# A change to a kernel

A Trainium2 kernel in raw Bass. Each change is traced through the code before it is run; then its result is given, and at the end why.

## The inputs

From the reference program:

~~~python
kernel_name = 'mk_gnn_ffn_d2_gnn_r32_637e79'
~~~

The reference program's inputs, by name, type and shape:

~~~text
x: float32 [3125, 256]
src: int32 [53125]
dst: int32 [53125]
L0_gnn_W: float32 [256, 256]
L0_gnn_att_src: float32 [4, 64]
L0_gnn_att_dst: float32 [4, 64]
L0_gnn_bias: float32 [256]
L0_ffn_W_gat: float32 [256, 16]
L0_ffn_att_src: float32 [4, 4]
L0_ffn_att_dst: float32 [4, 4]
L0_ffn_b_gat: float32 [16]
L0_ffn_ln_gamma: float32 [16]
L0_ffn_ln_beta: float32 [16]
L0_ffn_W1: float32 [4, 256, 512]
L0_ffn_b1: float32 [4, 512]
L0_ffn_W2: float32 [4, 512, 256]
L0_ffn_b2: float32 [4, 256]
L0_ffn_edge_index: int32 [2, 32768]
L1_gnn_W_in: float32 [256, 256]
L1_gnn_b_in: float32 [256]
L1_gnn_W_agg: float32 [3, 256, 256]
L1_gnn_W_self: float32 [3, 256, 256]
L1_gnn_b_hid: float32 [3, 256]
L1_gnn_W_out: float32 [256, 256]
L1_gnn_b_out: float32 [256]
L1_ffn_router_w: float32 [8, 256]
L1_ffn_w1: float32 [8, 256, 256]
L1_ffn_b1: float32 [8, 256]
L1_ffn_w2: float32 [8, 256, 256]
L1_ffn_b2: float32 [8, 256]
~~~

## The kernel

This version passes the check below. Parts that the changes do not touch are left out, as marked.

~~~python
import numpy as np
import concourse.bass as bass
from concourse import mybir
from contextlib import ExitStack, contextmanager
FP32 = mybir.dt.float32
F32R = mybir.dt.float32r
FP16 = mybir.dt.float16
BF16 = mybir.dt.bfloat16
I32 = mybir.dt.int32
ALU = mybir.AluOpType
ACT = mybir.ActivationFunctionType
AX = mybir.AxisListType.X
RMAX = bass.bass_isa.ReduceOp.max
N, D = 3125, 256
P, T = 125, 25
G, J = 5, 5
HEADS = 4
# ... lines 18 to 21 left out
CW = 458
NG = 7
CC = CW * NG
KQ = 5
SPREAD = 112
TILES = 4
CHUNKS = 7
CROWS = 128 * T
CS = CROWS * 512
# ... lines 31 to 37 left out
ROUND = 12582912.0
LANES = 128 * T
HALF = LANES // 2
ZW = 1792
NY, NX = 5, 8
NY2 = 3
SLOT = 5 * 500
RA0 = 3136
PRE = 6
BLOCKS, SLICES, KEPT = 7, 7 * 16, 19
RING2, NHID, NBUF = 4, 3, 6
PARTS = (slice(0, 8), slice(8, 20), slice(20, 25))
def tiles_of(c):
    return min(TILES, T - TILES * c)
# ... lines 52 to 57 stand in the diff
    return [g for g, l in enumerate(LAST_OF) if n == (l if l in ends else l + 1)]
def upto(n, per):
    return sum(per(k) for k in range(n))
class Chain:
# ... lines 62 to 72 left out
    def loop(self, turns, per):
        base, k = self.base, self.k
        with self.eng.Fori(0, turns) as i:
            self.base, self.k = base + (i * per + k), 0
            yield i
            assert self.k == per, (self.k, per)
        self.base, self.k = base, k + turns * per
def build_model(nc, x, src, dst, gat_W, gat_as, gat_ad, gat_b, rt_W, rt_as, rt_ad, rt_b, rt_gamma, rt_beta,
# ... lines 81 to 83 left out
    with ctx:
        def sb(name, shape, dt=FP32):
            return ctx.enter_context(nc.sbuf_tensor(name, shape, dt))
        def shared(name, floats, *groups):
            def bytes_of(sh, dt):
                return -(-(2 if dt in (FP16, BF16) else 4) * int(np.prod(sh[1:])) // 32) * 32
            size = -(-4 * floats // 32) * 32
            with nc.sbuf_tensor(name, [128, size // 4], FP32) as first:
                pass
            out = [first]
            for n, group in enumerate(groups):
                stack = ctx if n == len(groups) - 1 else ExitStack()
                out.append([stack.enter_context(nc.sbuf_tensor(k, sh, dt)) for k, sh, dt in group])
                rest = size - sum(bytes_of(sh, dt) for _, sh, dt in group)
                assert rest >= 0, (name, n, rest)
                if rest:
                    stack.enter_context(nc.sbuf_tensor(f"{name}_rest{n}", [128, rest // 4], FP32))
                if stack is not ctx:
                    stack.close()
            return out
        def sem(name):
            return ctx.enter_context(nc.semaphore(name))
        def dram(name, shape, dt=FP32):
            return nc.dram_tensor(name, shape, dt).ap()
        cells1 = dram("cells1", [ACELLS + 128 * 4 * ROWS1, 1], FP16)
# ... lines 109 to 114 stand in the diff
        virt_d = dram("virt_d", [32, HEADS * 260 + HEADS])
        virt2_d = dram("virt2_d", [SLOTS2, 192], BF16)
        virt2s_d = dram("virt2s_d", [SLOTS2, HEADS])
        y_d = dram("y_d", [KEPT, P, TILES * D])
        RA = sb("RA", [128, (RA0 + 12800) // 2])
        X = RA[0:P, RA0 // 2:RA0 // 2 + T * D].rearrange("p (t d) -> p t d", d=D)
# ... lines 121 to 124 left out
        at = 0
        def below(n):
# ... lines 127 to 129 left out
            return RA[:, at - n:at]
        s16 = below(3 * T * 16)[0:P].rearrange("p (k t c) -> p k t c", k=3, t=T)
# ... lines 132 to 138 stand in the diff
             ("V2", [128, T, HEADS, 32], BF16), ("V2a", [128, T, 64], BF16), ("tab2", [P, T, 24], FP32),
             ("onehot2", [128, T, 16], BF16), ("onehot2f", [128, T, 16], FP32), ("virt2", [16, 192], BF16), ("virt2s", [16, HEADS], FP32)],
            [("XT_b", [128, 2, CC], FP32), ("FW_b", [128, 8192], FP32), ("ybuf_a", [P, 4, TILES, D], FP32), ("gap_a", [128, RING2 * SLOT // 2 - 4 * TILES * D], FP32), ("hid_b", [128, NHID, 500], FP32), ("ystage_b", [P, 2, 512], FP32),
             ("ybuf_b", [P, 2, TILES, D], FP32), ("gap_b", [128, 952], FP32), ("diagt", [P, TILES, P], FP32)],
# ... lines 143 to 165 stand in the diff
        strip = sb("strip", [128, 2, HALF], FP16)
        columns_f = sb("columns_f", [32, CW])
        event_j = sb("event_j", [128, 32])
        event_i = sb("event_i", [32, 2])
        idx2 = sb("idx2", [128, 2, 128], I32)
        val2 = sb("val2", [128, 2, 128], FP16)
        W16 = sb("W16", [128, 2, 16])
        Wr = sb("Wr", [128, 2, 8])
        row_b = sb("row_b", [P, D])
        row16 = sb("row16", [P, 5, 16])
        b1_T = sb("b1_T", [128, 16])
        bin_T = sb("bin_T", [128, 2])
        bhid_T = sb("bhid_T", [128, 3, 2])
        ident = sb("ident", [128, 128])
        ident16 = sb("ident16", [128, 128], FP16)
        ones = sb("ones", [128, 128])
        lower = sb("lower", [128, 128])
# ... lines 183 to 187 left out
        ends_i = sb("ends_i", [128, 8], I32)
# ... lines 189 to 200 left out
        ln = sb("ln", [P, 8, T])
        small = sb("small", [P, 10, T, HEADS])
        below_s = sb("below_s", [128, T, HEADS])
        amax = sb("amax", [P, 2, HEADS])
        uv = sb("uv", [P, T, 8])
        gates = sb("gates", [P, T, 8])
        plus_s = sb("plus_s", [128, T, HEADS])
# ... lines 208 to 249 left out
        before, behind = take(128), take(128)
# ... lines 251 to 258 left out
        plain = SC[0:P, 5160:5160 + TILES * 20].rearrange("p (t c) -> p t c", c=20)
        rows_T2 = SC[0:HEADS * T, 5100:5100 + P]
# ... lines 261 to 266 stand in the diff
        y_last = ystage.rearrange("p a (e n) -> p (a e) n", e=2)
        b2_of = (RA[0:P, 1200:1200 + D], AM[0:P, 5768:5768 + D], AM[0:P, 5768 + D:5768 + 2 * D],
# ... lines 269 to 271 left out
        bank = [ctx.enter_context(nc.psum_tensor(f"bank{k}", [128, 512], FP32)) for k in range(8)]
# ... lines 273 to 279 left out
        ld_f1 = sem("ld_f1")
        z_row = sem("z_row")
# ... lines 282 to 294 left out
        NORM = [{k: sem(f"{k}_{i}") for k in names} for i, names in enumerate((("tr", "xT", "h", "hev"), ("xn", "tr", "xT", "h", "hev"), ("xn", "tr", "xT"), ("xn", "tr", "xT", "h", "hev")))]
        top_in = sem("top_in")
        top_mm = sem("top_mm")
# ... lines 298 to 314 left out
        scat = [sem(f"scat{k}") for k in range(3)]
        landed1 = sem("landed1")
        landed2 = sem("landed2")
        strip_in = [sem(f"strip_in{k}") for k in range(2)]
        strip_out = [sem(f"strip_out{k}") for k in range(2)]
        ld_a = [sem(f"ld_a{k}") for k in range(6)]
        ld_last = sem("ld_last")
        ld_row = [sem(f"ld_row{k}") for k in range(3)]
# ... lines 323 to 351 left out
        E1_ = {k: sem(f"{k}_e1") for k in ("up", "act", "dn", "acc", "gates", "gates_T", "bias", "added")}
        dev_rdy = sem("dev_rdy")
# ... lines 354 to 360 left out
        pre_acc = sem("pre_acc")
        gate1_rdy = sem("gate1_rdy")
# ... lines 363 to 369 left out
        w1_split = sem("w1_split")
        x_lo = sem("x_lo")
# ... lines 372 to 379 left out
        o_mm = sem("o_mm")
        o_acc = sem("o_acc")
        all_done = sem("all_done")
# ... lines 383 to 395 stand in the diff
        def free(n, j):
            return n + (2 if j == 0 else 1)
# ... lines 398 to 404 left out
        def ring2_of(c, s):
            at = (5 * c + s // 5) % RING2 * SLOT + (s % 5) * 500
# ... lines 407 to 410 left out
        FIRST, SECOND = 6, 8
        def units_at(g):
            done = lambda n: FIRST + SECOND + n - n // 6
# ... lines 414 to 419 left out
        sums_upto = lambda k: upto(k, lambda i: tiles_of(i // 4))
# ... lines 421 to 428 left out
        def _(sp):
            def spread(to, of, landed):
                sp.dma_start(to[0:SPREAD], of[0:SPREAD]).then_inc(landed, 16)
                sp.dma_start(to[SPREAD:P], of[SPREAD:P]).then_inc(landed, 16)
# ... lines 433 to 502 left out
            def arrived(c):
                sp.wait_ge(landed1, sp.value_load(needed1[0:1, c:c + 1], min_val=1, max_val=ROWS1))
# ... lines 505 to 516 left out
            for m in range(3):
                load_row(m)
# ... lines 519 to 524 stand in the diff
                    store_x1(c - 1)
# ... lines 526 to 611 left out
            sp.wait_ge(pre_st, 64 * KEPT)
# ... lines 613 to 615 left out
            for k in range(KEPT):
                if k >= NBUF:
# ... lines 618 to 625 stand in the diff
            def stream(q, g):
# ... lines 627 to 633 stand in the diff
            with sp.Fori(0, 3) as l:
                sp.wait_ge(gn_mm, l * NG + 1)
                sp.dma_start(Wself, gn_Wself[bass.ds(l, 1), :, :].rearrange("o (k p) n -> p (o k) n", p=128)).then_inc(ld_wself, 16)
                with sp.Fori(0, NG) as g:
                    stream(l * NG + g, g)
# ... lines 639 to 650 stand in the diff
            pool.memset(e_dst, 0).then_inc(idx_mem, 1)
            pool.memset(zsrc, 0.0).then_inc(idx_mem, 1)
            pool.memset(ident[:, :], 0.0).then_inc(consts, 1)
            pool.memset(ones[:, :], 1.0).then_inc(consts, 1)
# ... lines 655 to 657 left out
            pool.memset(below_s[:, :, :], 0.0).then_inc(consts, 1)
# ... lines 659 to 713 left out
            pool.memset(RD[:, :], 1.0).then_inc(rd_set, 1)
            N2 = NORM[2]
            for i, part in enumerate(PARTS[0:2]):
                pool.wait_ge(dev_rdy, i + 1)
                for n in range(part.start, part.stop):
                    if n >= J:
                        pool.wait_ge(N2["tr"], n - J + 1)
                    pool.tensor_scalar(xn_s[:, n % J, :], X[:, n, :], ln[:, 0, n:n + 1], ln[:, 5, n:n + 1], ALU.subtract, ALU.mult).then_inc(N2["xn"], 1)
# ... lines 722 to 740 stand in the diff
            pe.wait_ge(consts, 15)
# ... lines 742 to 746 left out
            def top_columns(n):
                pe.wait_ge(top_in, 2 * n + 1)
                pe.transpose(bank[4][0:HEADS, 0:P], amax[:, 0, :], ident[0:P, 0:P]).then_inc(top_mm, 1)
            def top_rows(n):
                pe.wait_ge(top_in, 2 * n + 2)
                mm(bank[5][0:P, 0:HEADS], ones[0:HEADS, 0:P], amax[0:HEADS, 1, :], start=True, stop=True).then_inc(top_mm, 1)
# ... lines 753 to 866 left out
                pe.sem_inc(s["tr"], 5)
# ... lines 868 to 1053 left out
            N3 = NORM[3]
# ... lines 1055 to 1059 left out
            def turn_x(n):
                pe.wait_ge(N3["xn"], n + 1)
                if n:
                    pe.wait_ge(N3["xT"], n)
                for k in range(2):
                    last = pe.transpose(bank[6][:, k * P:(k + 1) * P], xn_s[:, n % J, k * 128:(k + 1) * 128], ident[0:P, 0:P])
                last.then_inc(N3["tr"], 1)
            def scores_of(n):
                pe.wait_ge(N3["xT"], n + 1)
                if n:
                    pe.wait_ge(N3["hev"], n)
                for k in range(2):
                    last = mm(bank[7][0:P, 0:8], xT_s[:, n % 2, k, :], Wr[:, k, :], start=k == 0, stop=k == 1)
                last.then_inc(N3["h"], 1)
            for t in range(T):
                out_product(t)
                if 9 <= t < 9 + J + 1:
                    if t > 9:
# ... lines 1078 to 1148 stand in the diff
            in_x = x.rearrange("(p t) d -> p t d", t=T)
            act.wait_ge(ld_edges, 96)
            act.wait_ge(ld_edges2, 32)
            for a, b in ((0, SPREAD), (SPREAD, P)):
                act.dma_start(X[a:b], in_x[a:b]).then_inc(ld_x, 16)
# ... lines 1154 to 1158 left out
            fn(ln[:, 1, :], ln[:, 0, :], ACT.Copy, scale=-1.0 / D).then_inc(sums0, 1)
            act.wait_ge(sums0, 2)
            def evacuate(n):
                s = NORM[0]
                act.wait_ge(s["tr"], n + 1)
# ... lines 1164 to 1166 left out
            def take_h(n):
                s = NORM[0]
                got = bank[2 + n % 2][0:P, 0:264]
# ... lines 1170 to 1190 left out
                act.sem_inc(s["xT"], 2)
                if store:
                    act.sem_inc(s["hev"], 2)
# ... lines 1194 to 1396 left out
            def widen(q, t):
# ... lines 1398 to 1405 left out
                fn(turn32[:, t % KQ, :], piece[t // KQ][:, t % KQ, :], ACT.Copy).then_inc(t32_rdy, 1)
            with act.Fori(0, 3) as l:
                for t in range(KQ):
                    widen(l * NG, t)
                for t in range(T):
                    act.wait_ge(z_mm, l * T + (t + 1))
                    fn(Z_hi[:, t, :], bank[t % 2][0:P, 0:D], ACT.Copy).then_inc(z_hi, 1)
                with act.Fori(0, NG - 1) as g:
                    for t in range(KQ, T):
                        widen(l * NG + g, t)
                    for t in range(KQ):
# ... lines 1417 to 1452 stand in the diff
                copy_x(n)
                take_scores(n - 1)
# ... lines 1455 to 1490 stand in the diff
            tt, ts, stt = dve.tensor_tensor, dve.tensor_scalar, dve.scalar_tensor_tensor
            requests = served = 0
            def cast(shape, a, axis):
                return a.unsqueeze(axis).to_broadcast(shape)
# ... lines 1495 to 2141 left out
            with step.loop(3, NG * 7 + 1) as l:
# ... lines 2143 to 2146 left out
                with step.loop(NG, 7) as g:
# ... lines 2148 to 2162 left out
                    dve.sem_inc(ag_read, 1)
# ... lines 2164 to 2171 left out
            dve.sem_inc(o_acc, 2)
            dve.wait_ge(bout_in, 1)
            N3 = NORM[3]
            def take_out(t):
                dve.wait_ge(o_mm, t + 1)
                tt(X[:, t, :], bank[t % 2][0:P, 0:D], X[:, t, :], ALU.add).then_inc(o_acc, 1)
            def stats_out(t):
# ... lines 2179 to 2190 stand in the diff
                over = cast([P, nt, 8], top, 2)
                if part == 0:
                    step(dve.tensor_reduce(top, g8, AX, ALU.max))
                    tt(g8, g8, over, ALU.subtract).then_inc(f_in, 1)
                elif part == 1:
                    dve.wait_ge(f_out, count)
                    step(dve.tensor_reduce(top, g8, AX, ALU.add))
                    step(dve.reciprocal(top, top))
                elif part == 2:
                    step(tt(g8, g8, over, ALU.mult))
                elif part == 3:
                    top_two(g8, 8, uv[:, tiles, :])
                elif part == 4:
                    step(tt(g8, g8, uv[:, tiles, :], ALU.mult))
                elif part == 5:
                    step(dve.tensor_reduce(top, g8, AX, ALU.add))
                    step(ts(top, top, 1e-12, None, ALU.max))
                    step(dve.reciprocal(top, top))
                elif part == 6:
                    step(tt(g8, g8, over, ALU.mult))
                    dve.sem_inc(gate1_rdy, 1)
            first, others = slice(0, J), slice(J, T)
# ... lines 2213 to 2229 left out
            step(stats_out(T - 1))
            variance(others)
# ... lines 2232 to 2281 stand in the diff
        "L1_gnn_W_self", "L1_gnn_b_hid", "L1_gnn_W_out", "L1_gnn_b_out", "L1_ffn_router_w", "L1_ffn_w1",
        "L1_ffn_b1", "L1_ffn_w2", "L1_ffn_b2"]
# ... lines 2284 to 2301 left out
~~~

## The check

Each version is built for the chip and then run in the instruction-level simulator with its race detector on. The run must end, and the outputs must be finite and agree with the reference within bounds. A version can fail by a data race, a semaphore race, a deadlock, NaN or inf, wrong values, a read of memory that it has not written, or a refusal by the build. The simulator fills memory that was never written with NaN and refuses most reads of bytes that still belong to an earlier tile.

## Change 1, to the kernel above

~~~diff
--- before.py
+++ after.py
@@ -52,6 +52,10 @@
 def order_of(c):
     first = TILES * c // 5
     return [5 * ((first + i) % 5) + j for i in range(5) for j in range(5)]
+PAIRED = T - J
+SLOTS = (2 * PAIRED * P + 8 * 127) // 128
+WS = 2 * D + 2 * D + 2 + D
+XRING, YRING, WRING, GRING = 5, 3, 3, 8
 LAST_OF = [min(T - 1, (CW * g + CW - 1) // 128) for g in range(NG)]
 def chunks_behind(n):
     ends = [p.stop - 1 for p in PARTS]
@@ -109,6 +113,8 @@
         cells2 = dram("cells2", [ACELLS + 128 * 2 * 128, 1], FP16)
         cells_t = dram("cells_t", [128, T, CC], FP16)
         zeros = dram("zeros", [128, ZW])
+        xs_d = dram("xs_d", [7 * 128 * ZW // D, D])
+        ys_d = dram("ys_d", [SLOTS * 128, D])
         row_d1 = dram("row_d1", [HEADS * T, P])
         row_d2 = dram("row_d2", [HEADS * T, P])
         x1 = dram("x1", [P, T, D])
@@ -132,7 +138,7 @@
         at = 0
         Win = Wout = below(2 * D).rearrange("p (k n) -> p k n", k=2)
         Wself = below(2 * D).rearrange("p (k n) -> p k n", k=2)
-        VR, (V,), (_, FW, ring2, hid, ystage, V2, V2a, tab2, onehot2, onehot2f, virt2, virt2s), (_, _, ybuf_a, _, _, _, ybuf_b, _, diagt), (XT, *piece, turn32, Z_lo, Wagg, over_j, over_i, over, over_rest), (XT_hi, FW1, W1_hi, W1_lo, hh1_all, b2_1) = shared(
+        VR, (V,), (_, FW, ring2, hid, ystage, V2, V2a, tab2, onehot2, onehot2f, virt2, virt2s), (_, _, ybuf_a, _, _, _, ybuf_b, _, diagt), (XT, *piece, turn32, Z_lo, Wagg, over_j, over_i, over, over_rest), (xn_all, _, FWA, W1_hi, W1_lo, b2_1, gates1_T), (_, _, yg) = shared(
             "VR", T * 1040,
             [("V", [128, T, HEADS, 260], F32R)],
             [("XT_a", [128, 2, CC], FP32), ("FW", [128, 8192], FP32), ("ring2", [128, RING2 * SLOT], FP16), ("hid", [128, NHID, 500], FP32), ("ystage", [P, 2, 512], FP32),
@@ -143,23 +149,24 @@
             [("XT", [128, 2, CC], FP32)] + [(f"piece{k}", [128, KQ, CW], FP16) for k in range(KQ)]
             + [("turn32", [128, KQ, CW], F32R), ("Z_lo", [P, T, D], F32R), ("Wagg", [128, 3, 2, D], FP32), ("over_j", [128, T, 32], F32R),
                ("over_i", [32, CW], BF16), ("over", [32, 3, D], BF16), ("over_rest", [32, D], FP32)],
-            [("XT_hi", [128, 2, CC], F32R), ("FW1", [128, 8192], FP32), ("W1_hi", [128, 8 * 2 * D], F32R),
-             ("W1_lo", [128, 8 * 2 * D], F32R), ("hh1_all", [128, 4 * J * P], FP32), ("b2_1", [8, D], FP32)])
-        AM, (am, a32), (am2, side, RT), (ylate,), (Z_hi,), (XT_lo,) = shared(
+            [("xn_all", [P, T, D], FP32), ("xn_rest", [128, 2 * CC - T * D], FP32), ("FWA", [128, 8, WS], FP32), ("W1_hi", [128, 8 * 2 * D], F32R),
+             ("W1_lo", [128, 8 * 2 * D], F32R), ("b2_1", [8, D], FP32), ("gates1_T", [8, J, P], FP32)],
+            [("xn_b", [128, 2 * CC], FP32), ("FWA_b", [128, 8, WS], FP32), ("yg", [P, GRING, 2, D], FP32)])
+        AM, (am, a32), (am2, side, RT), (ylate,), (Z_hi,), (XT_hi, XT_lo, hh1_all, xsl) = shared(
             "AM", 6500,
             [("am", [128, NY, 500], F32R), ("a32", [128, NX, 500], F32R)],
             [("am2", [128, NY2, HEADS, 500], FP16), ("side", [128, 2, HEADS, 500], FP16), ("RT", [P, TILES, 192], FP32)],
             [("ylate", [P, 5, TILES * D], FP32)],
             [("Z_hi", [P, T, D], F32R)],
-            [("XT_lo", [128, 2, CC], F32R)])
-        SC, (_, onehot1), (row1, Eh, EA, O, XC), (row2, R0, R1), (RD, scaled), (_, gates1_T), (_, xn_s, xT_s) = shared(
+            [("XT_hi", [128, 2, 640], F32R), ("XT_lo", [128, 2, 640], F32R), ("hh1_all", [128, 4 * J * P], FP32), ("xsl", [128, XRING, D], FP32)])
+        SC, (_, onehot1), (row1, Eh, EA, O, XC), (row2, R0, R1), (RD, scaled), (wring, _, ysl), (_, xn_s, xT_s) = shared(
             "SC", 5980,
             [("SC_early", [128, 4136], FP32), ("onehot1", [128, T, 32], F32R)],
             [("row1", [128, 3, 500], FP32), ("Eh", [P, 2, TILES, 4, 65], FP32), ("EA", [P, TILES, 2, 2, 65], FP32),
              ("O", [P, TILES, 65], FP32), ("XC", [P, TILES, D], FP32)],
             [("row2", [128, 2, HEADS, 500], FP32), ("R0", [128, 500], FP32), ("R1", [64, 500], FP32)],
             [("RD", [128, CC], FP32), ("scaled", [128, 2, CW], FP32)],
-            [("SC_rank", [128, 2 * T * 64], FP32), ("gates1_T", [8, J, P], FP32)],
+            [("wring", [128, WRING, WS], FP32), ("SC_gap", [128, 4050 - WRING * WS], FP32), ("ysl", [128, YRING, D], FP32)],
             [("SC_low", [128, 4050], FP32), ("xn_s", [P, J, D], FP32), ("xT_s", [128, 2, 2, P], FP32)])
         idx1 = sb("idx1", [128, 4, ROWS1], I32)
         val1 = sb("val1", [128, 4, ROWS1], FP16)
@@ -261,6 +268,15 @@
         rows2_of = SC[0:P, 5400:5400 + HEADS * T]
         hb = AM[0:P, 0:T * 260].rearrange("p (t h c) -> p t h c", h=HEADS, c=65)
         pos2 = RA[:, 4000:4000 + W2]
+        hT = RA[:, 512:1024].rearrange("p (s m n) -> p s m n", s=2, m=2)
+        xTs = RA[:, 1024:1536].rearrange("p (s k n) -> p s k n", s=2, k=2)
+        first_of, second_of, work, ranks, sums_a, sums_b = (
+            small.rearrange("p a t h -> p (a t h)")[:, 8 * PAIRED * k:8 * PAIRED * (k + 1)].rearrange("p (t e) -> p t e", e=8) for k in range(6))
+        mass, mass2 = (below_s[0:P].rearrange("p t h -> p (t h)")[:, PAIRED * k:PAIRED * (k + 1)] for k in range(2))
+        fulls, ends_a, ends_b, backs = (plus_s[0:P].rearrange("p t h -> p (t h)")[:, 8 * k:8 * k + 8] for k in range(4))
+        slot_at = idx2[0:P, 0, 0:2 * PAIRED].rearrange("p (w t) -> p w t", w=2)
+        expert_of = idx2[0:1, 1, 0:SLOTS]
+        slot_no = idx1[0:1].rearrange("p a r -> p (a r)").bitcast(FP32)[:, 0:8 * SLOTS].rearrange("p (s e) -> p s e", e=8)
         xt_flat = XT[:, :, :].rearrange("p k n -> p (k n)")
         hh1 = hh1_all[:, :].rearrange("p (u m n) -> p u m n", u=2, m=2)
         ybuf = [ybuf_a[:, k] for k in range(4)] + [ybuf_b[:, k] for k in range(2)]
@@ -383,13 +399,16 @@
         stored = sem("stored")
         pe_steps = sem("pe_steps")
         LD_GN = 16 * (3 + 3)
-        LD_F1 = 16 * (16 + 2)
+        LD_F1 = 16 * (16 + 2 + 8)
         LD_F0 = 16 * 13
         rounds = lambda R, k: -(-(R - k) // 3)
         SCAT = [[0] * 3, [64 * rounds(ROWS1, k) for k in range(3)], [64 * rounds(ROWS1, k) + 32 * rounds(128, k) for k in range(3)]]
         LD_A3 = [16 * sum(q % 6 == k for q in range(5 * (CHUNKS - 1))) + 16 * sum(q % RING2 == k for q in range(5 * CHUNKS)) for k in range(NBUF)]
         LD_A2 = [16 * sum(q % 6 == k for q in range(5 * (CHUNKS - 1))) for k in range(RING2)]
         LD_ROW = [16 * -(-(CHUNKS * HEADS - k) // 3) for k in range(2)]
+        LD_X = [LD_A3[k] + 32 * sum(q % NBUF == k for q in range(KEPT)) for k in range(XRING)]
+        ST_Y = [16 * len(range(k, CHUNKS * HEADS, 3)) + (16 * len(range(k, CHUNKS, 2)) if k < 2 else 0) for k in range(YRING)]
+        LD_Y = [SCAT[2][k] + 16 * len(range(k, 2 * PAIRED, 3)) for k in range(3)]
         NZ1 = ACELLS // 2 // (128 * ZW)
         assert NZ1 * 2 * 128 * ZW == ACELLS
         block = ctx.enter_context(nc.Block())
@@ -519,6 +538,9 @@
             arrived(0)
             for i in range(5):
                 load_group(0, i)
+            xs_z = xs_d.rearrange("(k p n) d -> k p (n d)", k=7, p=128)
+            for k in range(7):
+                sp.dma_start(xs_z[k], zeros).then_inc(z_row, 16)
             for c in range(CHUNKS):
                 load_row(HEADS * c + 3)
                 if c:
@@ -618,8 +640,6 @@
                     sp.wait_ge(pre_acc, sums_upto(k - NBUF + 1))
                 spread(ybuf[k % NBUF], y_d[k].rearrange("p (t d) -> p t d", d=D), ld_a[k % NBUF])
             sp.wait_ge(pre_act, SLICES)
-            f1w1 = FW1[:, 0:4096].rearrange("p (e k n) -> p e k n", e=8, k=2)
-            f1w2 = FW1[:, 4096:8192].rearrange("p (e k n) -> p e k n", e=8, k=2)
             sp.dma_start(row_b[:, :], gn_bout.partition_broadcast(P)).then_inc(ld_bout, 16)
             with nc.allow_non_contiguous_dma(reason="biases, a few hundred elements"):
                 sp.dma_start(b1_T[:, :].unsqueeze(2), f1_b1.rearrange("e (m p) -> p (e m)", p=128).unsqueeze(2)).then_inc(ld_f1, 16)
@@ -627,7 +647,7 @@
                 for k in range(KQ):
                     sp.wait_ge(t32_rdy, q * T + (KQ * k + KQ))
                     sp.dma_start(piece[k][:, :, :], cells_t[:, KQ * k:KQ * k + KQ, bass.ds(g * CW, CW)]).then_inc(pc_ld[k], 16)
-            sp.wait_ge(z_row, 32)
+            sp.wait_ge(z_row, 16 * 9)
             for k in range(2):
                 sp.wait_ge(strip_out[k], 16 * T)
             sp.sem_inc(gn_mm, 1)
@@ -639,12 +659,30 @@
             sp.dma_start(Wout, gn_Wout.rearrange(wk, p=128)).then_inc(ld_wout, 16)
             sp.wait_ge(gn_mm, 3 * NG + 1)
             for e in range(8):
-                sp.dma_start(f1w1[:, e, :, :], f1_W1[e, :, :].rearrange(wk, p=128)).then_inc(ld_f1, 16)
-                sp.dma_start(f1w2[:, e, :, :], f1_W2[e, :, :].rearrange(wk, p=128)).then_inc(ld_f1, 16)
+                w1, w2 = (FWA[:, e, 2 * D * i:2 * D * i + 2 * D].rearrange("p (k n) -> p k n", k=2) for i in range(2))
+                sp.dma_start(w1, f1_W1[e, :, :].rearrange(wk, p=128)).then_inc(ld_f1, 16)
+                sp.dma_start(w2, f1_W2[e, :, :].rearrange(wk, p=128)).then_inc(ld_f1, 16)
+                sp.dma_start(FWA[:, e, 4 * D + 2:WS], f1_b2[e, :].partition_broadcast(128)).then_inc(ld_f1, 16)
             sp.dma_start(b2_1[:, :], f1_b2).then_inc(ld_f1, 16)
+            def load_slot(k):
+                if k >= XRING:
+                    sp.wait_ge(NORM[3]["tr"], T + k - XRING + 1)
+                sp.dma_start(xsl[:, k % XRING, :], xs_d[128 * k:128 * k + 128, :]).then_inc(ld_a[k % XRING], 16)
+            out_t = out.rearrange("(p t) d -> p t d", t=T)
+            sp.wait_ge(landed2, 128 + 1)
+            for k in range(XRING):
+                load_slot(k)
             sp.wait_ge(all_done, 1)
-            spread(out.rearrange("(p t) d -> p t d", t=T), X, stored)
-            sp.wait_ge(stored, 32)
+            spread(out_t[:, 0:J, :], X[:, 0:J, :], stored)
+            for k in range(SLOTS):
+                sp.wait_ge(o_acc, 2 + T + k + 1)
+                sp.dma_start(ys_d[128 * k:128 * k + 128, :], ysl[:, k % YRING, :]).then_inc(ld_row[k % YRING], 16)
+                if k + XRING < SLOTS:
+                    load_slot(k + XRING)
+            for g in range(1, G):
+                sp.wait_ge(pre_acc, sums_upto(4 * BLOCKS) + 2 * J * g)
+                spread(out_t[:, J * g:J * g + J, :], X[:, J * g:J * g + J, :], stored)
+            sp.wait_ge(stored, 32 * G)
         @block.gpsimd
         def _(pool):
             pool.memset(e_src, NOCELL).then_inc(idx_mem, 1)
@@ -722,19 +760,48 @@
             pool.wait_ge(ld_bout, 16)
             pool.wait_ge(N2["xn"], T)
             pool.tensor_tensor(X, X, row_b[:, :].unsqueeze(1).to_broadcast([P, T, D]), ALU.add).then_inc(bout_in, 1)
-            tmajor_hi, tmajor_lo = (x[:, :, 0:N].rearrange("p k (t n) -> p k t n", n=P) for x in (XT_hi, XT_lo))
-            def lower_x(n):
-                pool.wait_ge(NORM[3]["xT"], n + 1)
-                pool.tensor_tensor(tmajor_lo[:, :, n, :], xT_s[:, n % 2, :, :], tmajor_hi[:, :, n, :].bitcast(FP32), ALU.subtract).then_inc(x_lo, 1)
+            first_hi, first_lo = (x[:, :, 0:J * P].rearrange("p k (t n) -> p k t n", n=P) for x in (XT_hi, XT_lo))
+            N3 = NORM[3]
             for n in range(J):
-                lower_x(n)
+                pool.wait_ge(N3["xT"], n + 1)
+                pool.tensor_tensor(first_lo[:, :, n, :], xT_s[:, n % 2, :, :], first_hi[:, :, n, :].bitcast(FP32), ALU.subtract).then_inc(x_lo, 1)
             pool.wait_ge(ld_f1, LD_F1)
-            pool.tensor_copy(W1_hi[:, :], FW1[:, 0:4096]).then_inc(w1_split, 1)
+            hi, lo = (w[:, :].rearrange("p (e n) -> p e n", e=8) for w in (W1_hi, W1_lo))
+            pool.tensor_copy(hi, FWA[:, :, 0:2 * D]).then_inc(w1_split, 1)
             pool.wait_ge(w1_split, 1)
-            for a, b in ((0, 1024), (1024, 4096)):
-                pool.tensor_tensor(W1_lo[:, a:b], FW1[:, a:b], W1_hi[:, a:b].bitcast(FP32), ALU.subtract).then_inc(w1_split, 1)
-            for n in range(J, T):
-                lower_x(n)
+            for a, b in ((0, 2), (2, 8)):
+                pool.tensor_tensor(lo[:, a:b], FWA[:, a:b, 0:2 * D], hi[:, a:b].bitcast(FP32), ALU.subtract).then_inc(w1_split, 1)
+            pool.tensor_copy(FWA[:, :, 4 * D:4 * D + 2], b1_T[:, :].rearrange("p (e m) -> p e m", m=2)).then_inc(w1_split, 1)
+            pool.wait_ge(z_row, 16 * 9)
+            pool.wait_ge(gate1_rdy, 2)
+            pool.wait_ge(N3["xn"], T)
+            for k in range(2 * PAIRED):
+                w, j = k % 2, k // 2
+                if k >= 6:
+                    pool.wait_ge(scat[k % 3], SCAT[2][k % 3] + 16 * (k // 3 - 1))
+                pool.indirect_dma_start(
+                    out=xs_d, out_offset=bass.IndirectOffsetOnAxis(ap=slot_at[:, w, j:j + 1], axis=0),
+                    in_=xn_all[:, J + j, :], in_offset=None).then_inc(scat[k % 3], 16)
+            for k in range(3):
+                pool.wait_ge(scat[k], LD_Y[k])
+            pool.sem_inc(landed2, 1)
+            pool.wait_ge(w1_split, 4)
+            for k in range(SLOTS):
+                if k >= WRING:
+                    pool.wait_ge(o_acc, 2 + T + k - WRING + 1)
+                e = pool.value_load(expert_of[:, k:k + 1], min_val=0, max_val=7)
+                pool.tensor_copy(wring[:, k % WRING, :], FWA[:, bass.ds(e, 1), :].rearrange("p o n -> p (o n)")).then_inc(w1_split, 1)
+            for k in range(YRING):
+                pool.wait_ge(ld_row[k], ST_Y[k] + 16 * len(range(k, SLOTS, YRING)))
+            for j in range(PAIRED):
+                if j >= 3:
+                    pool.wait_ge(scat[j % 3], LD_Y[j % 3] + 32 * (j // 3))
+                if j >= GRING:
+                    pool.wait_ge(pre_acc, sums_upto(4 * BLOCKS) + 2 * (j - GRING + 1))
+                for w in range(2):
+                    pool.indirect_dma_start(
+                        out=yg[:, j % GRING, w, :], out_offset=None, in_=ys_d,
+                        in_offset=bass.IndirectOffsetOnAxis(ap=slot_at[:, w, j:j + 1], axis=0)).then_inc(scat[j % 3], 16)
         @block.tensor
         def _(pe):
             mm = pe.matmul
@@ -1078,71 +1145,108 @@
                         scores_of(t - 10)
                     if t < 9 + J:
                         turn_x(t - 9)
+            def turn_other(n):
+                pe.wait_ge(N3["xn"], n + 1)
+                pe.wait_ge(N3["xT"], n - 1)
+                for k in range(2):
+                    last = pe.transpose(bank[2 + n % 2][:, k * P:(k + 1) * P], xn_all[:, n, k * 128:(k + 1) * 128], ident[0:P, 0:P])
+                last.then_inc(N3["tr"], 1)
+            def scores_other(n):
+                pe.wait_ge(N3["xT"], n + 1)
+                pe.wait_ge(N3["hev"], n - 1)
+                for k in range(2):
+                    last = mm(bank[4 + n % 2][0:P, 0:8], xT_s[:, n % 2, k, :], Wr[:, k, :], start=k == 0, stop=k == 1)
+                last.then_inc(N3["h"], 1)
+            for n in range(J, T):
+                turn_other(n)
+                if n > J:
+                    scores_other(n - 1)
+            scores_other(T - 1)
             w1_hi, w1_lo = (w[:, :].rearrange("p (e k n) -> p e k n", e=8, k=2) for w in (W1_hi, W1_lo))
-            f1w2 = FW1[:, 4096:8192].rearrange("p (e k n) -> p e k n", e=8, k=2)
-            def up(g, e):
+            def up(e):
                 for m in range(2):
                     c = e * 2 + m
                     a = 2 * (c % 2)
-                    pe.wait_ge(E1_["act"], g * 16 + (c + 1))
+                    pe.wait_ge(E1_["act"], c + 1)
                     for lo, width, bk in ((0, 3 * P, a), (3 * P, 2 * P, a + 1)):
                         width += width % 2
                         terms = [(w, x, k) for w, x in ((w1_hi, XT_hi), (w1_hi, XT_lo), (w1_lo, XT_hi)) for k in range(2)]
                         for n, (w, x, k) in enumerate(terms):
-                            last = mm(bank[bk][:, 0:width], w[:, e, k, m * 128:(m + 1) * 128],
-                                      x[:, k, bass.ds(g * (J * P) + lo, width)], start=n == 0, stop=n == len(terms) - 1)
+                            last = mm(bank[bk][:, 0:width], w[:, e, k, m * 128:(m + 1) * 128], x[:, k, lo:lo + width], start=n == 0, stop=n == len(terms) - 1)
                     last.then_inc(E1_["up"], 1)
-            def down(g, e, j):
+            def down(e, j):
                 c = e * J + j
-                pe.wait_ge(E1_["act"], g * 16 + ((e + 1) * 2 + 2))
-                pe.wait_ge(E1_["acc"], g * (8 * J) + (c + 1))
+                pe.wait_ge(E1_["act"], (e + 1) * 2 + 2)
+                pe.wait_ge(E1_["acc"], c + 1)
                 for m in range(2):
-                    last = mm(bank[4 + c % 2][0:P, 0:D], hh1[:, e % 2, m, j * P:(j + 1) * P], f1w2[:, e, m, :], start=m == 0, stop=m == 1)
+                    last = mm(bank[4 + c % 2][0:P, 0:D], hh1[:, e % 2, m, j * P:(j + 1) * P], FWA[:, e, 2 * D + m * D:2 * D + (m + 1) * D], start=m == 0, stop=m == 1)
                 last.then_inc(E1_["dn"], 1)
-            def bias_of(g, k):
+            def bias_of(k):
                 if k == 24:
-                    pe.wait_ge(E1_["added"], g * 3)
-                    pe.wait_ge(E1_["gates_T"], g * 2 + 1)
+                    pe.wait_ge(gate1_rdy, 2)
                     for j in range(J):
-                        last = pe.transpose(bank[6 + j // 4][0:8, j % 4 * P:(j % 4 + 1) * P], uv[:, j, :], ident[0:P, 0:P])
+                        last = pe.transpose(bank[6 + j // 4][0:8, j % 4 * P:(j % 4 + 1) * P], gates[:, j, :], ident[0:P, 0:P])
                     last.then_inc(E1_["gates"], 1)
                 if k in (28, 29):
-                    pe.wait_ge(E1_["gates_T"], g * 2 + 2)
+                    pe.wait_ge(E1_["gates_T"], 1)
                     for j in range(2 * (k - 28), 2 * (k - 28) + 2):
                         last = mm(bank[6 + j // 2][0:P, (j % 2) * D:(j % 2 + 1) * D], gates1_T[0:8, j, :], b2_1[0:8, :], start=True, stop=True)
                     last.then_inc(E1_["bias"], 1)
                 if k == 32:
-                    pe.wait_ge(E1_["added"], g * 3 + 1)
+                    pe.wait_ge(E1_["added"], 1)
                     mm(bank[6][0:P, 0:D], gates1_T[0:8, 4, :], b2_1[0:8, :], start=True, stop=True).then_inc(E1_["bias"], 1)
             pe.wait_ge(ld_f1, LD_F1)
-            pe.wait_ge(w1_split, 2)
+            pe.wait_ge(w1_split, 3)
             pe.wait_ge(x_lo, J)
-            up(0, 0)
+            pe.wait_ge(N3["xT"], T)
+            up(0)
+            up(1)
+            pe.wait_ge(dev_rdy, 3)
+            chosen = uv[:, 0:PAIRED, :].rearrange("p t e -> p (t e)")
+            mm(bank[6][0:P, 0:8 * PAIRED], lower[0:P, 0:P], chosen, start=True, stop=True)
+            mm(bank[7][0:P, 0:8 * PAIRED], ones[0:P, 0:P], chosen, start=True, stop=True).then_inc(top_mm, 1)
+            pe.wait_ge(N3["hev"], T)
             for e in range(8):
-                if e == 1:
-                    pe.wait_ge(w1_split, 3)
-                if e + 1 < 8:
-                    up(0, e + 1)
+                if 1 < e + 1 < 8 and e:
+                    up(e + 1)
                 for j in range(J):
-                    down(0, e, j)
-                    k = e * J + j
-                    if 1 <= k <= T - J:
-                        scores_of(J + k - 1)
-                    if k < T - J:
-                        turn_x(J + k)
-                    if k == 24:
-                        pe.wait_ge(N3["hev"], T)
-                    bias_of(0, k)
-            pe.wait_ge(x_lo, T)
-            with pe.Fori(0, G - 1) as h:
-                g = h + 1
-                up(g, 0)
-                for e in range(8):
-                    if e + 1 < 8:
-                        up(g, e + 1)
-                    for j in range(J):
-                        down(g, e, j)
-                        bias_of(g, e * J + j)
+                    down(e, j)
+                    bias_of(e * J + j)
+            def turn_slot(k):
+                pe.wait_ge(ld_a[k % XRING], LD_X[k % XRING] + 16 * (k // XRING + 1))
+                if k >= 2:
+                    pe.wait_ge(N3["xT"], T + k - 1)
+                for i in range(2):
+                    last = pe.transpose(bank[k % 2][:, i * 128:(i + 1) * 128], xsl[:, k % XRING, i * 128:(i + 1) * 128], ident[:, :])
+                last.then_inc(N3["tr"], 1)
+            def up_slot(k):
+                pe.wait_ge(N3["xT"], T + k + 1)
+                pe.wait_ge(w1_split, 4 + k + 1)
+                if k >= 2:
+                    pe.wait_ge(N3["hev"], T + k - 1)
+                for m in range(2):
+                    for i in range(2):
+                        last = mm(bank[2 + k % 2][:, m * 128:(m + 1) * 128], wring[:, k % WRING, i * D + m * 128:i * D + (m + 1) * 128], xTs[:, k % 2, i, :],
+                                  start=i == 0 and m == 0, stop=i == 1, skip_group_check=True)
+                last.then_inc(N3["h"], 1)
+            def down_slot(k):
+                pe.wait_ge(N3["hev"], T + k + 1)
+                if k >= 2:
+                    pe.wait_ge(o_acc, 2 + T + k - 1)
+                for m in range(2):
+                    last = mm(bank[4 + k % 2][:, 0:D], hT[:, k % 2, m, :], wring[:, k % WRING, 2 * D + m * D:2 * D + (m + 1) * D], start=m == 0, stop=m == 1)
+                last.then_inc(o_mm, 1)
+            pe.wait_ge(E1_["act"], 18)
+            pe.wait_ge(E1_["acc"], 8 * J + 2)
+            turn_slot(0)
+            turn_slot(1)
+            up_slot(0)
+            for k in range(SLOTS):
+                if k + 2 < SLOTS:
+                    turn_slot(k + 2)
+                if k + 1 < SLOTS:
+                    up_slot(k + 1)
+                down_slot(k)
         @block.scalar
         def _(act):
             fn = act.activation
@@ -1417,36 +1521,32 @@
                         widen(l * NG + g + 1, t)
                 for t in range(KQ, T):
                     widen(l * NG + (NG - 1), t)
-            tmajor_hi = XT_hi[:, :, 0:N].rearrange("p k (t n) -> p k t n", n=P)
+            first_hi = XT_hi[:, :, 0:J * P].rearrange("p k (t n) -> p k t n", n=P)
             N3 = NORM[3]
             def copy_x(n):
                 act.wait_ge(N3["tr"], n + 1)
                 if n >= 2:
                     act.wait_ge(N3["h"], n - 1)
+                got = bank[6 if n < J else 2 + n % 2][:, 0:2 * P].rearrange("p (k n) -> p k n", k=2)
+                if n < J:
+                    fn(first_hi[:, :, n, :], got, ACT.Copy)
+                if 2 <= n < J + 2:
                     act.wait_ge(x_lo, n - 1)
-                got = bank[6][:, 0:2 * P].rearrange("p (k n) -> p k n", k=2)
-                fn(tmajor_hi[:, :, n, :], got, ACT.Copy)
                 fn(xT_s[:, n % 2, :, :], got, ACT.Copy).then_inc(N3["xT"], 1)
             def take_scores(n):
                 act.wait_ge(N3["h"], n + 1)
-                fn(gates[:, n, :], bank[7][0:P, 0:8], ACT.Copy).then_inc(N3["hev"], 1)
+                fn(gates[:, n, :], bank[7 if n < J else 4 + n % 2][0:P, 0:8], ACT.Copy).then_inc(N3["hev"], 1)
             def exp_of(tiles, count):
                 act.wait_ge(f_in, count)
                 fn(gates[:, tiles, :], gates[:, tiles, :], ACT.Exp).then_inc(f_out, 1)
-            def gelu(g, e):
+            def gelu(e):
                 for m in range(2):
                     c = e * 2 + m
                     a = 2 * (c % 2)
-                    act.wait_ge(E1_["up"], g * 16 + (c + 1))
+                    act.wait_ge(E1_["up"], c + 1)
                     for lo, width, bk in ((0, 3 * P, a), (3 * P, 2 * P, a + 1)):
                         last = fn(hh1[:, e % 2, m, lo:lo + width], bank[bk][:, 0:width], ACT.Gelu, bias=b1_T[:, c:c + 1])
                     last.then_inc(E1_["act"], 1)
-            def gates_now(g):
-                fn(uv[:, 0:J, :], gates[:, bass.ds(g * J, J), :], ACT.Copy).then_inc(E1_["gates_T"], 1)
-            def gates_out(g):
-                act.wait_ge(E1_["gates"], g + 1)
-                fn(gates1_T[:, 0:4, :].rearrange("e t p -> e (t p)"), bank[6][0:8, 0:4 * P], ACT.Copy)
-                fn(gates1_T[:, 4, :], bank[7][0:8, 0:P], ACT.Copy).then_inc(E1_["gates_T"], 1)
             root_of(slice(0, J), 7)
             copy_x(0)
             for n in range(1, J):
@@ -1455,36 +1555,42 @@
             take_scores(J - 1)
             root_of(slice(J, T), 8)
             exp_of(slice(0, J), 4)
+            copy_x(J)
+            for n in range(J + 1, T):
+                copy_x(n)
+                take_scores(n - 1)
+            take_scores(T - 1)
+            exp_of(slice(J, T), 5)
             act.wait_ge(ld_f1, LD_F1)
             act.sem_inc(E1_["act"], 2)
-            gelu(0, 0)
-            for e in range(8):
-                if e + 1 < 8:
-                    gelu(0, e + 1)
-                for j in range(J):
-                    k = e * J + j
-                    if 1 <= k <= T - J:
-                        take_scores(J + k - 1)
-                    if k < T - J:
-                        copy_x(J + k)
-                    if k == 22:
-                        act.wait_ge(gate1_rdy, 1)
-                        gates_now(0)
-                    if k == 25:
-                        gates_out(0)
-                    if k == 27:
-                        exp_of(slice(J, T), 5)
-            act.wait_ge(gate1_rdy, 2)
-            with act.Fori(0, G - 1) as h:
-                g = h + 1
-                gelu(g, 0)
-                for e in range(8):
-                    if e + 1 < 8:
-                        gelu(g, e + 1)
-                    if e == 3:
-                        gates_now(g)
-                    if e == 5:
-                        gates_out(g)
+            gelu(0)
+            gelu(1)
+            for e in range(2, 8):
+                gelu(e)
+                if e == 5:
+                    act.wait_ge(E1_["gates"], 1)
+                    fn(gates1_T[:, 0:4, :].rearrange("e t p -> e (t p)"), bank[6][0:8, 0:4 * P], ACT.Copy)
+                    fn(gates1_T[:, 4, :], bank[7][0:8, 0:P], ACT.Copy).then_inc(E1_["gates_T"], 1)
+            def take_turned(k):
+                act.wait_ge(N3["tr"], T + k + 1)
+                if k >= 2:
+                    act.wait_ge(N3["h"], T + k - 1)
+                fn(xTs[:, k % 2, :, :].rearrange("p k n -> p (k n)"), bank[k % 2][:, 0:D], ACT.Copy).then_inc(N3["xT"], 1)
+            def hidden_slot(k):
+                act.wait_ge(N3["h"], T + k + 1)
+                if k >= 2:
+                    act.wait_ge(o_mm, T + k - 1)
+                for m in range(2):
+                    last = fn(hT[:, k % 2, m, :], bank[2 + k % 2][:, m * 128:(m + 1) * 128], ACT.Gelu, bias=wring[:, k % WRING, 4 * D + m:4 * D + m + 1])
+                last.then_inc(N3["hev"], 1)
+            take_turned(0)
+            take_turned(1)
+            hidden_slot(0)
+            for k in range(SLOTS):
+                if k + 2 < SLOTS:
+                    take_turned(k + 2)
+                if k + 1 < SLOTS:
+                    hidden_slot(k + 1)
         @block.vector
         def _(dve):
             step = Chain(dve, dve_chain)
@@ -2179,12 +2285,11 @@
                 dve.wait_ge(o_acc, t + 3)
                 return dve.bn_stats(stats[:, t, :], X[:, t, :])
             def normal(n):
-                if n >= J:
-                    dve.wait_ge(N3["tr"], n - J + 1)
-                ts(xn_s[:, n % J, :], X[:, n, :], ln[:, 0, n:n + 1], ln[:, 5, n:n + 1], ALU.subtract, ALU.mult).then_inc(N3["xn"], 1)
+                to = xn_s[:, n, :] if n < J else xn_all[:, n, :]
+                ts(to, X[:, n, :], ln[:, 0, n:n + 1], ln[:, 5, n:n + 1], ALU.subtract, ALU.mult).then_inc(N3["xn"], 1)
             def keep(n):
                 dve.wait_ge(N3["xn"], n + 1)
-                step(tt(X[:, n, :], X[:, n, :], xn_s[:, n % J, :], ALU.add))
+                step(tt(X[:, n, :], X[:, n, :], xn_s[:, n, :] if n < J else xn_all[:, n, :], ALU.add))
             def weigh(tiles, part, count):
                 g8, top = gates[:, tiles, :], ln[:, 0, tiles]
                 nt = tiles.stop - tiles.start
@@ -2232,50 +2337,103 @@
             dve.wait_ge(N3["hev"], J)
             weigh(first, 0, 4)
             deviation(others, 8)
-            for n in range(J, 2 * J):
+            dve.wait_ge(o_mm, T)
+            for n in range(J, T):
                 normal(n)
             for part in range(1, 7):
                 weigh(first, part, 4)
             dve.sem_inc(E1_["acc"], 2)
-            def add_bias(g, k):
+            g8, top = gates[:, others, :], ln[:, 0, others]
+            shape = [P, PAIRED, 8]
+            ts(backs, ends_i[0:P, :], -1.0, 9.0, ALU.mult, ALU.add)
+            ts(slot_no, cast([1, SLOTS, 8], columns_f[0:1, 0:SLOTS], 2), 1.0, None, ALU.mult)
+            dve.wait_ge(N3["hev"], T)
+            weigh(others, 0, 5)
+            weigh(others, 1, 5)
+            weigh(others, 2, 5)
+            back = cast(shape, backs, 1)
+            def highest(of, at, value):
+                step(dve.tensor_reduce(value, of, AX, ALU.max))
+                step(tt(work, of, cast(shape, value, 2), ALU.is_equal))
+                step(tt(work, work, back, ALU.mult))
+                step(dve.tensor_reduce(top, work, AX, ALU.max))
+                step(tt(at, back, cast(shape, top, 2), ALU.is_equal))
+            highest(g8, first_of, mass)
+            step(stt(ranks, first_of, -4.0, g8, ALU.mult, ALU.add))
+            highest(ranks, second_of, mass2)
+            step(tt(uv[:, 0:PAIRED, :], first_of, second_of, ALU.add))
+            dve.sem_inc(dev_rdy, 1)
+            step(tt(top, mass, mass2, ALU.add))
+            step(ts(top, top, 1e-12, None, ALU.max))
+            step(dve.reciprocal(top, top))
+            tt(mass, mass, top, ALU.mult)
+            step(tt(mass2, mass2, top, ALU.mult))
+            dve.wait_ge(top_mm, 5)
+            totals = bank[7][0:P, 0:8 * PAIRED].rearrange("p (t e) -> p t e", e=8)
+            step(dve.tensor_copy(sums_a, totals))
+            of, to, d = sums_a, sums_b, 1
+            while d < PAIRED:
+                dve.tensor_copy(to[:, 0:d], of[:, 0:d])
+                step(tt(to[:, d:], of[:, d:], of[:, 0:PAIRED - d], ALU.add))
+                of, to, d = to, of, 2 * d
+            tt(ranks, bank[6][0:P, 0:8 * PAIRED].rearrange("p (t e) -> p t e", e=8), of, ALU.add)
+            step(ts(fulls, of[:, PAIRED - 1, :], 1.0 / 128, 127.0 / 256, ALU.mult, ALU.add))
+            tt(ranks, ranks, totals, ALU.subtract)
+            step(ts(fulls, fulls, ROUND, None, ALU.add))
+            step(ts(fulls, fulls, -ROUND, None, ALU.add))
+            of, to = fulls, ends_a
+            for d in (1, 2, 4):
+                dve.tensor_copy(to[:, 0:d], of[:, 0:d])
+                step(tt(to[:, d:], of[:, d:], of[:, 0:8 - d], ALU.add))
+                of, to = to, ends_b if to is ends_a else ends_a
+            step(tt(to, of, fulls, ALU.subtract))
+            step(ts(to, to, 128.0, None, ALU.mult))
+            step(tt(ranks, ranks, cast(shape, to, 1), ALU.add))
+            step(tt(slot_no, slot_no, cast([1, SLOTS, 8], of[0:1, :], 1), ALU.is_ge))
+            for w, at in enumerate((first_of, second_of)):
+                step(tt(at, at, ranks, ALU.mult))
+                step(dve.tensor_reduce(top, at, AX, ALU.add))
+                step(dve.tensor_copy(slot_at[:, w, :], top))
+            lone_row = row16[0:1].rearrange("p a b -> p (a b)")[:, 0:SLOTS]
+            step(dve.tensor_reduce(lone_row, slot_no, AX, ALU.add))
+            step(ts(expert_of, lone_row, 7.0, None, ALU.min))
+            dve.sem_inc(gate1_rdy, 1)
+            def add_bias(k):
                 if k == 30:
-                    dve.wait_ge(E1_["acc"], g * (8 * J) + 32)
+                    dve.wait_ge(E1_["acc"], 32)
                     for h in range(2):
-                        dve.wait_ge(E1_["bias"], g * 3 + h + 1)
-                        to = X[:, bass.ds(g * J + 2 * h, 2), :].rearrange("p t c -> p (t c)")
+                        dve.wait_ge(E1_["bias"], h + 1)
+                        to = X[:, 2 * h:2 * h + 2, :].rearrange("p t c -> p (t c)")
                         tt(to, to, bank[6 + h][0:P, 0:2 * D], ALU.add).then_inc(E1_["added"], 1)
-                    dve.wait_ge(E1_["added"], g * 3 + 2)
+                    dve.wait_ge(E1_["added"], 2)
                 if k == 35:
-                    dve.wait_ge(E1_["acc"], g * (8 * J) + 37)
-                    dve.wait_ge(E1_["bias"], g * 3 + 3)
-                    tt(X[:, g * J + 4, :], X[:, g * J + 4, :], bank[6][0:P, 0:D], ALU.add).then_inc(E1_["added"], 1)
-                    dve.wait_ge(E1_["added"], g * 3 + 3)
-            def accumulate(g, k):
-                e, j = k // J, k % J
-                n = g * J + j
-                dve.wait_ge(E1_["dn"], g * (8 * J) + (k + 1))
+                    dve.wait_ge(E1_["acc"], 37)
+                    dve.wait_ge(E1_["bias"], 3)
+                    tt(X[:, 4, :], X[:, 4, :], bank[6][0:P, 0:D], ALU.add).then_inc(E1_["added"], 1)
+                    dve.wait_ge(E1_["added"], 3)
+            for k in range(8 * J):
+                add_bias(k)
+                e, n = k // J, k % J
+                dve.wait_ge(E1_["dn"], k + 1)
                 if e:
-                    dve.wait_ge(E1_["acc"], g * (8 * J) + (k - J + 3))
+                    dve.wait_ge(E1_["acc"], k - J + 3)
                 stt(X[:, n, :], bank[4 + k % 2][0:P, 0:D], gates[:, n, e:e + 1], X[:, n, :], ALU.mult, ALU.add).then_inc(E1_["acc"], 1)
-            for k in range(8 * J):
-                add_bias(0, k)
-                accumulate(0, k)
-                if k < T - J:
+                if k < PAIRED:
                     keep(J + k)
-                    if 2 * J + k < T:
-                        normal(2 * J + k)
-                if k == 22:
-                    dve.wait_ge(N3["hev"], T)
-                    weigh(others, 0, 5)
-                if 31 <= k < 37:
-                    weigh(others, k - 30, 5)
-            with step.loop(G - 1, 0) as h:
-                g = h + 1
-                for k in range(8 * J):
-                    add_bias(g, k)
-                    accumulate(g, k)
-            dve.wait_ge(E1_["acc"], G * 8 * J + 2)
+            dve.wait_ge(E1_["acc"], 8 * J + 2)
             dve.sem_inc(all_done, 1)
+            for k in range(SLOTS):
+                dve.wait_ge(o_mm, T + k + 1)
+                if k >= YRING:
+                    dve.wait_ge(ld_row[k % YRING], ST_Y[k % YRING] + 16 * (k // YRING))
+                tt(ysl[:, k % YRING, :], bank[4 + k % 2][:, 0:D], wring[:, k % WRING, 4 * D + 2:WS], ALU.add).then_inc(o_acc, 1)
+            done = sums_upto(4 * BLOCKS)
+            for j in range(PAIRED):
+                n = J + j
+                dve.wait_ge(scat[j % 3], LD_Y[j % 3] + 32 * (j // 3 + 1))
+                stt(X[:, n, :], yg[:, j % GRING, 0, :], mass[:, j:j + 1], X[:, n, :], ALU.mult, ALU.add).then_inc(pre_acc, 1)
+                dve.wait_ge(pre_acc, done + 2 * j + 1)
+                stt(X[:, n, :], yg[:, j % GRING, 1, :], mass2[:, j:j + 1], X[:, n, :], ALU.mult, ALU.add).then_inc(pre_acc, 1)
 _INS = ["x", "src", "dst", "L0_gnn_W", "L0_gnn_att_src", "L0_gnn_att_dst", "L0_gnn_bias", "L0_ffn_W_gat",
         "L0_ffn_att_src", "L0_ffn_att_dst", "L0_ffn_b_gat", "L0_ffn_ln_gamma", "L0_ffn_ln_beta", "L0_ffn_W1",
         "L0_ffn_b1", "L0_ffn_W2", "L0_ffn_b2", "L0_ffn_edge_index", "L1_gnn_W_in", "L1_gnn_b_in", "L1_gnn_W_agg",
~~~

### Trace

1. The hunks in order.
- Constants: PAIRED=20, SLOTS=(5000+1016)//128=47, WS=1282, XRING 5, YRING 3, WRING 3, GRING 8.
- DRAM xs_d (6272x256) and ys_d (6016x256).
- VR, AM and SC re-partitioned: xn_all, FWA, yg; XT_hi, XT_lo, hh1_all, xsl; wring, ysl.
- Views hT and xTs in RA, routing scratch in small, below_s, plus_s, idx1 and idx2.
- Counts LD_F1, LD_X, ST_Y, LD_Y.
- SP: seven zeroing DMAs on z_row, FWA loads, slot loads, slot stores, output by groups.
- Pool: weight split, 40 scatters, 47 wring copies, 40 gathers.
- PE, ACT, DVE: all router tiles early, experts densely for tiles 0 to 4, by slot for the other 20.

2. Space, in floats with 32-byte rounding. VR first new group: 6400+16+10256+4096+4096+256+632=25752 of 26000. Second: 6416+10256+4096=20768; both put FWA at 6416, and yg starts at 16672, where W1_hi starts. AM: 1280+1280+2500+1280=6340 of 6500 (hh1_all rounds up to 2504, giving 6344). SC: wring 3848, gap 208, so ysl starts at 4056, the same offset as xn_s (16200 bytes rounds to 16224). Everything fits, and `wring` does not reach xn_s.

3. Do the overlays destroy live data? xn_all covers XT. The write is `normal(n)` for n=5..24 after `dve.wait_ge(o_mm, T)`, so every out product has read XT. FWA now runs to 16672 over more of Z_lo; its DMAs wait `gn_mm, 3 * NG + 1`, and old FW1 already reached into Z_lo (14472 against 14608). W1_lo now reaches 24864, over Wagg and over_j, but Pool writes it after ld_f1, which follows the same wait. hT is RA 512..1024 (Wself), xTs 1024..1536, and X starts at 1568. Closed.

4. Router tiles. turn_other(5) uses bank 3, (6) bank 2; xT>=n-1 means copy n-2 is done. scores_other uses banks 5 and 4 with hev>=n-1. copy_x(5) and (6) wait x_lo 4 and 5, so Pool has read the xT_s slot; copy_x(24) waits h>=23. up(0) waits xT>=T, which frees banks 2 and 3, and xn T follows all DVE reads of banks 0 and 1. XT_hi is read at columns 0..376 and 375..625, all inside the 625 written.

5. Ranking. The matmuls go to banks 6 and 7 after dev_rdy 3; DVE waits top_mm 5, with four earlier increments if top_columns and top_rows run twice. Whether dev_rdy stood at 2 before rests on left-out lines; the printed Pool waits use 1 and 2. Prefix doubling d=1,2,4,8,16 ends in sums_b. Ceiling: total 1 gives 0.504, rounded 1; 128 gives 1.496, rounded 1; 129 gives 1.504, rounded 2; 0 gives 0. The ends loop finishes in ends_a, with starts in ends_b. Ranks at most 6015, inside both DRAM arrays. slot_no counts the ends at or below the slot, capped at 7. Each VectorE instruction has one PSUM input. The values of ends_i and lower are set in left-out lines.

6. Could reads of unsettled DVE results occur? `tt(mass, ...)` has no step, but the following step and several more precede its reader. The unstepped `tt(ranks, bank...)` is followed by a step before the in-place subtraction. ln[:,0] is overwritten by weigh(others,0) after hev T, hence after all normals completed. Closed.

7. Dense part, group 0. act starts at 2: c=2 waits 3, which is gelu c=0. At k=24 PE has issued up(5); ACT finishes gelu(5), then waits gates 1, which PE posts after gate1_rdy 2. DVE posted that before its accumulation loop. k=28 waits gates_T 1; k=32 waits added 1. hh1 slot reuse is ordered because up(e+1) is issued after down(e-1), and the Trainium skill's TensorE page says matmuls complete in program order. No cycle.

8. Scatter. xs_d zeroing is awaited by `z_row, 16 * 9` (2 old, 7 new), and xn T and gate1_rdy 2 cover sources and indices. The question is `scat[k % 3]` at k=6, waiting base+16 while k=0 and k=3 are both unfinished. The skill's DMA page warns that increments of two DMAs sharing a semaphore can mix. The wait only bounds the number in flight: no byte is reused on it, and the full LD_Y (14, 13, 13 transfers) is awaited before landed2. It remains a possible semaphore complaint, not a data fault; both transfers come from one Pool queue.

9. Slots. k=0: SP loads xsl 0 after landed2 129; PE transposes into bank 0; ACT copies to xTs 0; up_slot(0) writes bank 2 with start only at m=0,i=0. By the skill's PSUM page that clears the whole bank's bits, so m=1,i=0 overwrites. k=20: wring slot 2 waits o_acc 2+T+18, slot 17 accumulated; bank 2 waits hev T+19; hT waits o_mm T+19; ysl slot 2 waits ST_Y[2]+96, six stores. k=46: turn_slot(46) is issued in turn 44, then up_slot(46) in turn 45. load_slot(k+5) waits tr T+k+1, already posted. PE first waits act 18 and acc 42, so banks 0 to 5 are free. All 1282 columns of FWA are written: w1, w2, b1 by Pool before w1_split 4, b2 by DMA.

10. Gather. Pool awaits every store (16, 16, 15 slots per semaphore), then j>=3 waits both earlier gathers on its semaphore in full, j>=8 waits the two additions of j-8. DVE waits 32*(j//3+1), and chains its two additions through pre_acc. keep(5..24) ran in k<20. SP waits pre_acc plus 10, 20, 30, 40 for groups 1 to 4, stored 160.

11. Weighing. No printed line yields a certain fault. The riskiest access is the wring copy over slot k-3, closed by `o_acc, 2 + T + k - WRING + 1`. The remaining risks are the lagged scat wait, the left-out base counts and 47 register loads on Pool. The forecast is a pass.

Verdict before the run: it passes the check (chance of passing: 68 in 100).

### Result

The version failed with a semaphore race.

~~~text
SemaphoreRace: Pool (I-3897) waits for semaphore $158 scat0 >= 3632, which can be met by Pool (I-3879) (incremented it to 3632) and also by Pool (I-3888) (incremented it to 3648): on hardware the wait may pass after either.
~~~

## Trying a fix

Step 8 found it: at k=6 Pool waits on scat0 for `SCAT[2][k % 3] + 16 * (k // 3 - 1)`, likely 3632, while scatters k=0 (I-3879) and k=3 (I-3888) are both in flight. The repair counts both, 3648; the full-count waits elsewhere hold.

~~~diff
--- before.py
+++ after.py
@@ -779,5 +779,5 @@
                 w, j = k % 2, k // 2
                 if k >= 6:
-                    pool.wait_ge(scat[k % 3], SCAT[2][k % 3] + 16 * (k // 3 - 1))
+                    pool.wait_ge(scat[k % 3], SCAT[2][k % 3] + 16 * (k // 3))
                 pool.indirect_dma_start(
                     out=xs_d, out_offset=bass.IndirectOffsetOnAxis(ap=slot_at[:, w, j:j + 1], axis=0),
~~~

Before scatter k, exactly k // 3 earlier scatters use its semaphore, so the wait now counts all of them, and the next increment is ordered after it. The awaited increments are already issued, so no deadlock arises, and the LD_Y totals are unchanged. The risk is a second fault in code reached later, such as the slot loads, the `wring` copies, the gathers or a count resting on left-out lines. A pass is somewhat likelier than not. Chance of passing: 66 in 100.

The patched version passed the check.

The pass confirms that counting every scatter issued on the semaphore removes the complaint; the version was not run on a chip. This cures the race, since each uncounted increment now comes after the wait. From k=6 on it gives up the second outstanding scatter per semaphore; six semaphores would be one way to keep it. The "likely 3632" rests on `ROWS1`, set in a left-out line; the message itself prints 3632 as the value waited for. No other printed wait shows the slip.

## Why change 1 failed

The rule: an increment that a wait does not count must be ordered after that wait or after the increments it counts. The scatter of k=3 was ordered after neither. Before the change this loop and its waits did not exist.

A chip would probably give right results (not run): scatters only read `xn_all` and `slot_at` and write distinct rows, and `LD_Y` is awaited in full before `pool.sem_inc(landed2, 1)`.

The trace in hindsight. Step 8 reached the fault and let it go, as "a possible semaphore complaint, not a data fault; both transfers come from one Pool queue", and step 11 ranked it as a remaining risk. Step 11 also stated that no printed line yields a certain fault, which is false: the scatter wait does.

Two things were misjudged. A semaphore race is its own way to fail the check, whether or not data is reused. One queue is no protection either: nothing orders the engines over which a DMA's packets may be spread.

The gather loop in the same hunk showed the contrast. Its `if j >= 3` waits `LD_Y[j % 3] + 32 * (j // 3)`, the full count issued on that semaphore. The failing scatter wait trails the issued count by one transfer on every trip from k=6 on, with no wait between k=0 and k=3, so the complaint was certain from the printed lines. The patched version asks for the full count as the gathers do. The space sums of step 2 and the slot counts of steps 9 and 10 hold on a recount.

To carry over. When a change rotates DMAs over a few semaphores, compare each wait value with the total already issued on that semaphore. If the value is lower, each transfer left uncounted must be ordered after those that the wait counts; otherwise the check reports a semaphore race even where the wait guards no buffer.
